# A change to a kernel

A Trainium2 kernel in raw Bass. Each change is traced through the code before it is run; then its result is given, and at the end why.

## The inputs

From the reference program:

~~~python
kernel_name = 'mk_recurrent_d1_jaxref_r4_9406a7'
_drawn_inputs = setup_inputs
def setup_inputs(seed: int=0):
    np.random.seed(seed)
    _w = jnp.asarray
    def _L0_attn_setup():
        import jax, jax.numpy as jnp
        import numpy as np
        import math
        EMBED_DIM = 256
        NUM_HEADS = 16
        HEAD_DIM = EMBED_DIM // NUM_HEADS
        key = jax.random.key(seed)
        ks = jax.random.split(key, 5)
        B, S, D = (2, 512, EMBED_DIM)
        s = 1.0 / math.sqrt(D)
        x = jax.random.normal(ks[0], (B, S, D), dtype=jnp.float32)
        W_qkv = jax.random.normal(ks[1], (3 * D, D), dtype=jnp.float32) * s
        b_qkv = jax.random.normal(ks[2], (3 * D,), dtype=jnp.float32) * 0.01
        W_out = jax.random.normal(ks[3], (D, D), dtype=jnp.float32) * s
        b_out = jax.random.normal(ks[4], (D,), dtype=jnp.float32) * 0.01
        return {'x': x, 'W_qkv': W_qkv, 'b_qkv': b_qkv, 'W_out': W_out, 'b_out': b_out}
    _L0_attn_in = _L0_attn_setup()
    def _L0_ffn_setup():
        import jax, jax.numpy as jnp
        import numpy as np
        B, S, H = (2, 1024, 256)
        I = 128
        E = 8
        TOPK = 2
        NGROUP = 2
        TOPK_GROUP = 1
        ROUTED_SCALE = 1.0
        def _silu(x):
            return x * jax.nn.sigmoid(x)
        key = jax.random.key(seed)
        ks = jax.random.split(key, 9)
        def w(k, shape, s=0.05):
            return jax.random.normal(k, shape, dtype=jnp.float32) * s
        return {'hidden_states': jax.random.normal(ks[0], (B, S, H), dtype=jnp.float32), 'router_weight': w(ks[1], (E, H)), 'correction_bias': w(ks[2], (E,)), 'w_gate': w(ks[3], (E, H, I)), 'w_up': w(ks[4], (E, H, I)), 'w_down': w(ks[5], (E, I, H)), 'sw_gate': w(ks[6], (H, I)), 'sw_up': w(ks[7], (H, I)), 'sw_down': w(ks[8], (I, H))}
    _L0_ffn_in = _L0_ffn_setup()
    _d = {'L0_attn_x': _L0_attn_in['x'], 'L0_attn_W_qkv': _L0_attn_in['W_qkv'], 'L0_attn_b_qkv': _L0_attn_in['b_qkv'], 'L0_attn_W_out': _L0_attn_in['W_out'], 'L0_attn_b_out': _L0_attn_in['b_out'], 'L0_ffn_router_weight': _L0_ffn_in['router_weight'], 'L0_ffn_correction_bias': _L0_ffn_in['correction_bias'], 'L0_ffn_w_gate': _L0_ffn_in['w_gate'], 'L0_ffn_w_up': _L0_ffn_in['w_up'], 'L0_ffn_w_down': _L0_ffn_in['w_down'], 'L0_ffn_sw_gate': _L0_ffn_in['sw_gate'], 'L0_ffn_sw_up': _L0_ffn_in['sw_up'], 'L0_ffn_sw_down': _L0_ffn_in['sw_down']}
    _x0 = _d['L0_attn_x']
    _d['L0_attn_x'] = jax.random.normal(jax.random.fold_in(jax.random.key(seed), 1), (4, 2048, 256), dtype=_x0.dtype)
    del _x0
    return _d
def setup_inputs(seed=0):
    import zlib
    import numpy as np
    out = dict(_drawn_inputs(seed))
    spreads = {}
    factors = {'L0_attn_b_qkv': 35.608,
     'L0_attn_b_out': 44.359,
     'L0_ffn_correction_bias': 14.972,
     'L0_ffn_router_weight': 3.602}
    for name, (base, spread) in spreads.items():
        noise = np.random.default_rng([zlib.crc32(name.encode()), seed]).standard_normal(out[name].shape)
        drawn = base * np.exp(spread * noise) if base else spread * noise
        out[name] = jnp.asarray(drawn.astype(out[name].dtype))
    for name, factor in factors.items():
        out[name] = (out[name] * factor).astype(out[name].dtype)
    return out
~~~

## The kernel

This version passes the check below. Parts that the changes do not touch are left out, as marked.

~~~python
import collections
import itertools
from contextlib import ExitStack
import numpy as np
import concourse.bass as bass
from concourse import mybir
ALU = mybir.AluOpType
ACT = mybir.ActivationFunctionType
AX = mybir.AxisListType
RMAX = bass.bass_isa.ReduceOp.max
F32 = mybir.dt.float32
BF16 = mybir.dt.bfloat16
# ... lines 13 to 15 left out
P = 128
B, S, D = 4, 2048, 256
H, HD = 16, 16
E, I = 8, 128
NE = E + 1
BH = B * H
DC = D // P
TB = 512
NBLK = B * S // TB
BPB = S // TB
TT = TB // P
# ... lines 27 to 37 left out
TILE_IN = 256
# ... lines 39 to 48 left out
XS = 2.0 ** 11
VW = 32
EXPERTS = (E, *range(E))
LIFT = 32.0
# ... lines 53 to 55 left out
QS = 2.0 ** 9
SCORE = QS * QS * HD ** 0.5
SLOPE_AT, POS_AT = 2.0 ** 15, 2.0 ** 5
SHIFT_AT_Q, SHIFT_AT_K = 2.0 ** 8, 2.0 ** 12
HALF = 64
# ... lines 61 to 204 left out
    def sb(self, name, shape, dt=F32):
        return self.ctx.enter_context(self.nc.sbuf_tensor(f"{name}_{self.tag}", shape, dt))
    def ps(self, name, shape, dt=F32):
        return self.ctx.enter_context(self.nc.psum_tensor(f"{name}_{self.tag}", shape, dt))
    def sem(self, name):
        handle = self.nc.alloc_semaphore(name=f"{name}_{self.tag}")
        self.held.append(handle)
        return handle
class Steps:
    def __init__(self, engine, sem, per):
        self.engine, self.sem, self.per = engine, sem, per
    def begin(self, turn):
        self.turn, self.k = turn, 0
    def __call__(self, ins):
        self.k += 1
        ins.then_inc(self.sem, 1)
# ... lines 221 to 223 left out
def tokens_stage(nc, a, keep):
    gate_all = keep["gate_all"]
    with ExitStack() as ctx:
        r = Room(nc, ctx, "tok", keep)
        ident = r.sb("ident", [P, P])
        head_sum = r.sb("head_sum", [P, DC, VW], BF16)
# ... lines 230 to 244 left out
        scale = r.sb("scale", [P, 3])
        undo = keep["undo"]
# ... lines 247 to 253 stand in the diff
        xT = r.sb("xT", [P, 2, 2, DC, TB], F16)
        stats = r.sb("stats", [P, TT, 6])
# ... lines 256 to 259 left out
        qk = r.sb("qk", [P, 2 * DC, TB])
        parts = r.sb("parts", [P, 4, 2, TB], F16)
        squares = r.sb("squares", [P, 3 * DC, TB], BF16)
        shift = r.sb("shift", [P, TB], F16)
# ... lines 264 to 266 left out
        stat, logits = keep["stat"], keep["logits"]
        T = r.ps("T", [P, DC, TB])
        GU = r.ps("GU", [P, 4, TB])
        VY = r.ps("VY", [P, 2, TB])
        PRODUCTS = [(c, w, x) for c in range(DC) for w, x in ((0, 0), (0, 1), (1, 0))]
# ... lines 272 to 277 stand in the diff
        xn_stored = [r.sem(f"xn_stored{n}") for n in range(2)]
        turned = r.sem("turned")
# ... lines 280 to 292 left out
        v_mm = r.sem("v_mm")
        logit_mm = r.sem("logit_mm")
        logit_out = r.sem("logit_out")
        own_mm = r.sem("own_mm")
        qk_out = r.sem("qk_out")
        v_out = r.sem("v_out")
        v_stored = r.sem("v_stored")
        part1 = r.sem("part1")
        part2 = r.sem("part2")
        squared = r.sem("squared")
        const_in = r.sem("const_in")
# ... lines 304 to 309 stand in the diff
        hid_ready = r.sem("hid_ready")
        down_mm = r.sem("down_mm")
# ... lines 312 to 316 left out
        for c in range(DC):
            rows = slice(c * P, (c + 1) * P)
            for n, (w, sw) in enumerate((("w_gate", "sw_gate"), ("w_up", "sw_up"))):
                gu_loads += [(raw_gu[:, c, n, 0:E, :], a[w][:, rows, :].rearrange("e p i -> p e i")),
# ... lines 321 to 327 stand in the diff
        ]
# ... lines 329 to 331 left out
        q_stack = keep["q_stack"].rearrange("(n r) s -> n r s", r=HALF)
        k_stack = keep["k_stack"].rearrange("(n r) s -> n r s", r=HALF)
        v_rows = keep["values"].rearrange("(n p) k -> p n k", p=P)
        block_rows = lambda rows, j: rows[j * TB:(j + 1) * TB, :].rearrange("(t p) d -> p t d", p=P)
        with nc.Block() as block:
            @block.sync
            def _(sp):
                def load_x(j):
                    sp.dma_start(x_raw[:, j % 3], block_rows(x_rows, j)).then_inc(x_in[j % 3], 16)
                def store_block(j):
                    b, g = divmod(j, BPB)
                    cols = slice(g * TB, (g + 1) * TB)
                    for k, m in enumerate(ORDER):
# ... lines 345 to 348 left out
                        for n, part in enumerate((0, 0, 1) if m < DC else (0, 1, 0)):
                            sp.dma_start(dst[:, n * HD + 1:(n + 1) * HD + 1, :], parts[:, k, part, :]).then_inc(parts_out[k], 16)
# ... lines 351 to 357 stand in the diff
                    sp.dma_start(block_rows(keep["xn"], j), x[:, j % 2]).then_inc(xn_stored[j % 2], 16)
                load_x(0)
                with nc.allow_non_contiguous_dma(reason="512 biases, once"):
                    for group, sem in ((first_loads, raw_in), (gu_loads[:4], raw_gu_in[0]), (gu_loads[4:], raw_gu_in[1]), (loads, loaded)):
# ... lines 362 to 365 left out
                for b in range(B):
                    sp.dma_start(q_stack[b * H:(b + 1) * H, BIAS:HALF, :], a["q_const"]).then_inc(const_in, 16)
                    sp.dma_start(k_stack[b * H:(b + 1) * H, BIAS:HALF, :], a["k_const"]).then_inc(const_in, 16)
# ... lines 369 to 373 left out
                sp.wait_ge(loaded, ALL_LOADED)
# ... lines 375 to 395 left out
                sp.wait_ge(shift_out, 16 * NBLK)
                sp.wait_ge(v_stored, 16 * NBLK)
                sp.wait_ge(const_in, 16 * 3 * B)
            @block.tensor
            def _(pe):
# ... lines 401 to 408 left out
                def chunks(j, ms):
                    for m in ms:
                        for k, (c, w, x) in enumerate(PRODUCTS):
                            mm = pe.matmul(GU[:, m, :], w_qkv[:, w, c, m * P:(m + 1) * P], xT[:, j % 2, x, c, :],
                                           start=(k == 0), stop=(k == len(PRODUCTS) - 1))
                        mm.then_inc(qk_mm, 1)
                def k_chunks(j):
                    pe.wait_ge(xT_high, 2 * j + 2)
# ... lines 417 to 422 stand in the diff
                    if j > 0:
                        pe.wait_ge(hid_ready, j)
                    chunks(j, ORDER[2:])
                def values(j):
                    if j > 0:
                        pe.wait_ge(y_out, j)
                    for t in range(TT):
                        for k, (c, w, x) in enumerate(PRODUCTS):
                            mm = pe.matmul(VY[:, t // 2, (t % 2) * D:(t % 2 + 1) * D], xT[:, j % 2, x, c, t * P:(t + 1) * P],
                                           w_qkv[:, w, c, 2 * D:3 * D], start=(k == 0), stop=(k == len(PRODUCTS) - 1))
                    mm.then_inc(v_mm, 1)
                def router(j):
                    pe.wait_ge(qk_out, 4 * j + 2)
                    for t in range(TT):
                        for k, (c, w, x) in enumerate(PRODUCTS):
                            mm = pe.matmul(GU[:, 3, t * E:(t + 1) * E], xT[:, j % 2, x, c, t * P:(t + 1) * P],
                                           w_r[:, w, c, :], start=(k == 0), stop=(k == len(PRODUCTS) - 1))
                    mm.then_inc(logit_mm, 1)
                def gate_up(j):
                    pe.wait_ge(qk_out, 4 * j + 4)
                    for n in range(2):
                        for k, (c, w, x) in enumerate(PRODUCTS):
                            mm = pe.matmul(GU[:, n, :], w_gu[:, w, c, n, E, :], xT[:, j % 2, x, c, :],
                                           start=(k == 0), stop=(k == len(PRODUCTS) - 1))
# ... lines 447 to 453 stand in the diff
                                           start=(c == 0), stop=(c == DC - 1))
                    mm.then_inc(own_mm, 1)
                def down(j):
                    pe.wait_ge(hid_ready, j + 1)
                    pe.wait_ge(v_out, j + 1)
                    for t in range(TT):
                        mm = pe.matmul(VY[:, t // 2, (t % 2) * D:(t % 2 + 1) * D], hid[:, t * P:(t + 1) * P],
                                       w_d[:, E, :], start=True, stop=True)
                    mm.then_inc(down_mm, 1)
# ... lines 463 to 467 left out
                for j in range(NBLK):
# ... lines 469 to 473 left out
                    if j == 0:
# ... lines 475 to 485 stand in the diff
                for n, (lo, hi) in enumerate(((0, 2), (2, 3))):
                    pool.wait_ge(peaked, n + 1)
                    nc.gpsimd.partition_all_reduce(power[:, lo:hi], peak[:, lo:hi], P, RMAX).then_inc(topped, 1)
                for j in range(NBLK):
                    for k, m in enumerate(ORDER):
                        pool.wait_ge(part1, 4 * j + k + 1)
                        nc.gpsimd.tensor_tensor(parts[:, k, 1, :], qk[:, m, :], parts[:, k, 0, :],
                                                ALU.subtract).then_inc(part2, 1)
            @block.scalar
            def _(act):
                def high(n, dst, src):
                    nc.scalar.activation(dst, src, ACT.Copy, scale=scale[:, n:n + 1]).then_inc(w_high, 1)
                def size(dst, src):
                    nc.scalar.activation(dst, src, ACT.Abs).then_inc(sized, 1)
                def root(j):
                    act.wait_ge(var_ready, j + 1)
                    nc.scalar.activation(std[:], var[:], ACT.Sqrt).then_inc(std_ready, 1)
                def split(j, k):
                    act.wait_ge(qk_out, 4 * j + k + 1)
                    if j > 0:
                        act.wait_ge(parts_out[k], 48 * j)
                    nc.scalar.copy(parts[:, k, 0, :], qk[:, ORDER[k], :]).then_inc(part1, 1)
                def square(j):
                    if j > 0:
                        act.wait_ge(own_mm, j)
                    nc.scalar.activation(squares[:, 0:2 * DC, :].rearrange("p c n -> p (c n)"),
                                         qk[:].rearrange("p c n -> p (c n)"), ACT.Square).then_inc(squared, 1)
                def take_logits(j):
                    act.wait_ge(logit_mm, j + 1)
                    nc.scalar.activation(logits[:, j * TT:(j + 1) * TT, :].rearrange("p t e -> p (t e)"), GU[:, 3, 0:TT * E],
                                         ACT.Copy, scale=undo[:, 1:2]).then_inc(logit_out, 1)
                def take_xT(j):
# ... lines 518 to 520 left out
                    for c in range(DC):
                        nc.scalar.activation(xT[:, j % 2, 0, c, :], T[:, c, :], ACT.Copy, scale=XS).then_inc(xT_high, 1)
                def gated(j):
                    act.wait_ge(gu_mm, j + 1)
# ... lines 525 to 534 stand in the diff
                size(size_r, raw_r.rearrange("p c n -> p (c n)"))
                for c in range(DC):
# ... lines 537 to 542 left out
                root(1)
                act.wait_ge(scaled, 2)
# ... lines 545 to 560 stand in the diff
                ln = Steps(dve, ln_step, 3)
                once = Steps(dve, r.sem("dve_once"), 8)
                once.begin(0)
                def peaks(n, sizes, count):
                    dve.wait_ge(sized, count)
                    return v.tensor_reduce(peak[:, n:n + 1], sizes, AX.X, ALU.max)
                def scales(lo, hi, n):
                    dve.wait_ge(topped, n + 1)
                    top, mask = power[:, lo:hi], 0x7F800000
                    once(v.tensor_scalar(top, top, 2.0 ** -96, None, ALU.max))
                    once(v.tensor_scalar(top.bitcast(I32), top.bitcast(I32), mask, None, ALU.bitwise_and))
                    v.tensor_scalar(undo[:, lo:hi], top, 2.0 ** -14 / XS, None, ALU.mult)
                    once(v.reciprocal(scale[:, lo:hi], top))
                    last = v.tensor_scalar(scale[:, lo:hi], scale[:, lo:hi], 2.0 ** 14, None, ALU.mult)
                    if n == 0:
                        once(last)
                        last = v.tensor_scalar(undo_q[:], undo[:, 0:1], QS, None, ALU.mult)
                    last.then_inc(scaled, 1)
                def low_part(n, w, raw):
                    dve.wait_ge(w_high, n + 1)
                    v.scalar_tensor_tensor(out=w[:, 1], in0=raw, scalar=scale[:, n:n + 1], in1=w[:, 0],
                                           op0=ALU.mult, op1=ALU.subtract).then_inc(w_low, 1)
                def ln_stats(j):
                    ln.begin(j)
                    dve.wait_ge(x_in[j % 3], 16 * (j // 3 + 1))
                    for t in range(TT):
                        last = v.bn_stats(stats[:, t, :], x_raw[:, j % 3, t, :])
                    ln(last)
                    v.memset(idle[:], 0.0)
                    for t in range(TT):
                        last = v.bn_aggr(mv[:, t, :], stats[:, t, :])
                    ln(last)
                    v.tensor_scalar(var[:], mv[:, :, 1], 1e-5, None, ALU.add).then_inc(var_ready, 1)
                def ln_apply(j):
# ... lines 595 to 599 left out
                    for t in range(TT):
                        ins = v.tensor_scalar(x[:, j % 2, t, :], x_raw[:, j % 3, t, :], mv[:, t, 0:1], rstd[:, t:t + 1], ALU.subtract, ALU.mult)
                    ins.then_inc(xn_ready, 1)
                    ln.end()
                def take_qk(j, k):
                    m = ORDER[k]
                    dve.wait_ge(qk_mm, 4 * j + k + 1)
# ... lines 607 to 631 stand in the diff
                    for c in range(DC):
                        dve.wait_ge(xT_high, 2 * j + c + 1)
                        ins = v.scalar_tensor_tensor(out=xT[:, j % 2, 1, c, :], in0=T[:, c, :], scalar=XS, in1=xT[:, j % 2, 0, c, :],
                                                     op0=ALU.mult, op1=ALU.subtract)
                    ins.then_inc(xT_low, 1)
                def gated(j):
# ... lines 638 to 650 stand in the diff
                peaks(1, size_r, 2).then_inc(peaked, 1)
                scales(0, 2, 0)
# ... lines 653 to 655 left out
                ln_stats(1)
# ... lines 657 to 659 left out
                once(half)
                v.tensor_tensor(peak[:, 2:3], peak[:, 2:3], peak[:, 3:4], ALU.max).then_inc(peaked, 1)
                scales(2, 3, 1)
                for c in range(DC):
# ... lines 664 to 666 left out
                    v.scalar_tensor_tensor(out=low, in0=flat_gu(c), scalar=scale[:, 2:3], in1=high,
                                           op0=ALU.mult, op1=ALU.subtract).then_inc(w_low, 1)
                dve.wait_ge(loaded, ALL_LOADED)
                v.tensor_scalar(b_qk[:], b_qk[:], QS, None, ALU.mult).then_inc(scaled, 1)
                dve.wait_ge(scaled, 3)
# ... lines 672 to 689 stand in the diff
    FOLDS = [0, *itertools.accumulate(len(c.folds) for c in CHUNKS)]
    NF = FOLDS[NC]
# ... lines 692 to 705 left out
    with ExitStack() as ctx:
# ... lines 707 to 709 left out
        V_raw = [r.sb(f"V_raw{n}", [P, KT, HD]) for n in range(2)]
        V = [r.sb(f"V{n}", [P, KT, VW]) for n in range(2)]
# ... lines 712 to 738 left out
        GU = r.ps("GU", [P, 2, TILE_IN])
# ... lines 740 to 743 left out
        earlier = r.sb("earlier", [P, P], BF16)
# ... lines 745 to 767 left out
        loaded = r.sem("loaded")
# ... lines 769 to 808 left out
        with nc.Block() as block:
            @block.sync
            def _(sp):
                def load_head(n):
                    par = n % 2
                    for dst, rows in ((K[par][0], k_rows), (Q[par], q_rows)):
                        for half in range(2):
                            sp.dma_start(dst[HALF * half:HALF * (half + 1), :], rows[n]).then_inc(stacks_in[par], 16)
# ... lines 817 to 819 left out
                def store(n):
                    par, width = n % 2, block_of(n % H)
                    sp.wait_ge(out_ready, n + 1)
                    for g in range(BPB):
                        dst = weighted[n].rearrange("r (j g c) -> r g j c", g=BPB, c=width)
                        sp.dma_start(dst[:, g], out[par][VW * g:VW * g + HD, :].rearrange("r (j c) -> r j c", c=width)).then_inc(o_out[par], 16)
                        line = keep["sums"][n + H:n + H + 1, :].rearrange("o (j g c) -> o g j c", g=BPB, c=width)
                        sp.dma_start(line[:, g], out[par][VW * g + HD:VW * g + SUMS, :].rearrange("r (j c) -> r j c", c=width)).then_inc(o_out[par], 16)
# ... lines 828 to 837 left out
                for dst, src in ((turn[:], a["turn"]), (decay[:], a["decay"]), (limit[:], a["limit"]), (ident[:], a["ident"])):
                    sp.dma_start(dst, src).then_inc(loaded, 16)
# ... lines 840 to 847 left out
                for n in range(3):
                    sp.dma_start(pair[:, n, :], keep["stats"][n * VW:n * VW + H, :]).then_inc(peaks_in, 16)
# ... lines 850 to 922 left out
            def _(pe):
# ... lines 924 to 989 left out
                def down(i):
                    pe.wait_ge(ff_hid, i + 1)
                    for t in range(2):
                        mm = pe.matmul(TY[:, t * D:(t + 1) * D], hid[:, t * P:(t + 1) * P], w[:, i % 3, WGU:WROW],
                                       start=True, stop=True)
                    mm.then_inc(ff_down, 1)
# ... lines 996 to 1022 left out
            def _(act):
# ... lines 1024 to 1030 left out
                for b in range(B):
                    for c, chunk in enumerate(CHUNKS):
# ... lines 1033 to 1037 left out
                        nc.scalar.activation(probs[chunk.step % DEPTH][:, chunk.base:chunk.base + chunk.width],
                                             SC[:, c % SLOTS, start:start + chunk.width], ACT.Exp, scale=1 / SCORE).then_inc(expd, 1)
# ... lines 1040 to 1042 left out
            def _(dve):
# ... lines 1044 to 1049 left out
                def stage_v(n):
                    dve.wait_ge(v_loaded[n % 2], 16 * (n // 2 + 1))
                    v.tensor_copy(V[n % 2][:, :, 0:HD], V_raw[n % 2][:]).then_inc(v_in, 1)
# ... lines 1053 to 1085 left out
                def gated(i):
                    dve.wait_ge(ff_tanh, i + 1)
                    dve.wait_ge(ff_gu, 2 * i + 2)
                    if i > 0:
                        dve.wait_ge(ff_down, i)
                    v.scalar_tensor_tensor(out=hid[:], in0=th[:], scalar=1.0, in1=GU[:, 0, :],
                                           op0=ALU.add, op1=ALU.mult).then_inc(ff_half, 1)
                    dve.wait_ge(ff_half, i + 1)
                    v.scalar_tensor_tensor(out=hid[:], in0=GU[:, 1, :], scalar=halve[:, 1:2], in1=hid[:],
                                           op0=ALU.mult, op1=ALU.mult).then_inc(ff_hid, 1)
# ... lines 1096 to 1108 left out
                def route():
# ... lines 1110 to 1128 left out
                    for g in range(2):
                        ins = v.tensor_tensor(choice[:, :, 4 * g:4 * g + 4], choice[:, :, 4 * g:4 * g + 4],
# ... lines 1131 to 1209 left out
                undo = keep["undo"][:, 2:3]
                v.tensor_scalar(halve[:, 0:1], undo, 0.5, None, ALU.mult)
                v.scalar_tensor_tensor(out=halve[:, 1:2], in0=undo, scalar=0.5, in1=undo, op0=ALU.mult, op1=ALU.mult)
                v.tensor_reduce(peaks[0:3 * VW, :], keep["stat"][0:3 * VW, :].rearrange("p (b g) -> p b g", b=B), AX.X, ALU.max)
                v.memset(peaks[3 * VW:P, :], 0.0).then_inc(peaked, 1)
                dve.wait_ge(v_ones, 1)
                dve.wait_ge(loaded, 64)
# ... lines 1217 to 1219 left out
                for n in range(BH):
# ... lines 1221 to 1223 left out
                    for i, c in enumerate(chunks):
# ... lines 1225 to 1236 left out
                        for tile in ff_due("hid", NC * b + c):
                            gated(tile)
# ... lines 1239 to 1249 left out
                steps(v.tensor_reduce(fine[:], least[:], AX.X, ALU.min))
# ... lines 1251 to 1258 left out
                steps(v.tensor_reduce(within[:], room[:], AX.X, ALU.min))
# ... lines 1260 to 1262 left out
def deliver_stage(nc, a, keep, out_dram):
    gate_all = keep["gate_all"]
    with ExitStack() as ctx:
# ... lines 1266 to 1277 stand in the diff
        gated = r.sem("gated")
        biased, weighed, done = r.sem("biased"), r.sem("weighed"), r.sem("done")
        stored = [r.sem(f"stored{n}") for n in range(2)]
        IN = 16 * (2 * DC + 1)
        heads = keep["weighted"].rearrange("(n r) q -> n r q", r=HD)
        results = out_dram.rearrange("b s d -> (b s) d")
        x_rows = a["x"].rearrange("b s d -> (b s) d")
        block_rows = lambda rows, j: rows[j * TB:(j + 1) * TB, :].rearrange("(t p) d -> p t d", p=P)
        with nc.Block() as block:
# ... lines 1287 to 1292 stand in the diff
                    cols = slice(u * TB, (u + 1) * TB)
                    if b > 0:
                        sp.wait_ge(done, j - BPB + 1)
                    for c in range(DC):
# ... lines 1297 to 1299 left out
                        sp.dma_start(per[:, u, c, :], line.unsqueeze(1).broadcast_to([8, HD, TB])).then_inc(block_in[u], 16)
                    sp.dma_start(x[:, u], block_rows(x_rows, j)).then_inc(block_in[u], 16)
            @block.scalar
            def _(act):
# ... lines 1304 to 1306 left out
                for j in range(NBLK):
                    tiles = gate_all[:, j * TT:(j + 1) * TT, :].rearrange("p t d -> p (t d)")
                    nc.scalar.activation(tiles, tiles, ACT.Silu).then_inc(gated, 1)
# ... lines 1310 to 1316 left out
            def _(pool):
                for j in range(NBLK):
                    b, u = divmod(j, BPB)
                    pool.wait_ge(block_in[u], IN * (b + 1))
# ... lines 1321 to 1333 stand in the diff
                                           w_o[:, c, :], start=(c == 0), stop=(c == DC - 1))
                    mm.then_inc(projected, 1)
            @block.vector
            def _(dve):
                v = nc.vector
                def scale(j):
# ... lines 1340 to 1342 left out
                def finish(j):
# ... lines 1344 to 1348 left out
                    v.tensor_tensor(yy, Z[:, j % 2].rearrange("p a (b d) -> p (a b) d", d=D),
                                    b_o[:].unsqueeze(1).broadcast_to([P, TT, D]), ALU.add).then_inc(biased, 1)
                    dve.wait_ge(gated, j + 1)
                    dve.wait_ge(biased, j + 1)
# ... lines 1353 to 1360 stand in the diff
                    finish(j)
def general_tokens_stage(nc, a, keep):
    x_all, gate_all = keep["x_all"], keep["gate_all"]
    with ExitStack() as ctx:
# ... lines 1365 to 1383 left out
        scale = r.sb("scale", [P, 3])
        undo = r.sb("undo", [P, 3])
# ... lines 1386 to 1388 left out
        b_v = r.sb("b_v", [P, D])
        b_c = r.sb("b_c", [P, E])
        b_o = r.sb("b_o", [P, D])
        gated_b = r.sb("gated_b", [P, 1, D])
        x = r.sb("x", [P, TT, D])
        v_block = r.sb("v_block", [P, H, TT, HD])
# ... lines 1395 to 1400 left out
        qk = r.sb("qk", [P, 2 * DC, TB])
        rest = r.sb("rest", [P, TB])
        parts = r.sb("parts", [P, 2, 3, TB], BF16)
        shift = r.sb("shift", [H, 3, TB], BF16)
# ... lines 1405 to 1418 left out
        T = r.ps("T", [P, DC, TB])
        GU = r.ps("GU", [P, 4, TB])
        Y = r.ps("Y", [P, 2, TB])
# ... lines 1422 to 1425 left out
        loaded = r.sem("loaded")
# ... lines 1427 to 1442 left out
        v_mm = r.sem("v_mm")
        logit_mm = r.sem("logit_mm")
        own_mm = r.sem("own_mm")
        qk_out = r.sem("qk_out")
        v_out = r.sem("v_out")
        v_stored = r.sem("v_stored")
# ... lines 1449 to 1454 left out
        own_ready = r.sem("own_ready")
        own_read = r.sem("own_read")
        shift_ready = r.sem("shift_ready")
        shift_out = r.sem("shift_out")
# ... lines 1459 to 1490 left out
        with nc.Block() as block:
            @block.sync
            def _(sp):
                def load_x(j):
                    sp.dma_start(x_all[:, bass.ds(j * TT, TT), :], x_rows[bass.ds(j * TB, TB), :].rearrange("(t p) d -> p t d", p=P)).then_inc(x_in, 16)
                def store_parts(b, g):
                    j = b * BPB + g
                    for k, m in enumerate(ORDER):
# ... lines 1499 to 1504 left out
                        if k == 0:
                            sp.wait_ge(v_out, j + 2)
                            sp.dma_start(v_rows[:, bass.ds(b * H, H), g * TT * HD:(g + 1) * TT * HD],
                                         v_block[:].rearrange("p h t d -> p h (t d)")).then_inc(v_stored, 16)
                    sp.wait_ge(shift_ready, j + 1)
                    for n in range(3):
                        sp.dma_start(shifts[bass.ds(b * H, H), n, g * TB:(g + 1) * TB], shift[:, n, :]).then_inc(shift_out, 16)
                load_x(0)
                with nc.allow_non_contiguous_dma(reason="512 biases, once"):
                    for group, sem in ((first_loads, raw_in), (gu_loads[:4], raw_gu_in[0]), (gu_loads[4:], raw_gu_in[1]), (loads, loaded)):
# ... lines 1515 to 1528 left out
                sp.wait_ge(shift_out, 16 + 48 * NBLK)
                sp.wait_ge(v_stored, 16 + 16 * NBLK)
            @block.tensor
            def _(pe):
                def gate_up(j, par, e):
                    if e < 2:
                        pe.wait_ge(qk_out, 4 * j + 4 - 2 * e)
# ... lines 1536 to 1542 left out
                def down(j, e):
                    pe.wait_ge(hid_ready, NE * j + e + 1)
                    if e == 0:
                        pe.wait_ge(sig, j + 1)
                    else:
                        pe.wait_ge(added, NE * j + e)
                    for t in range(TT):
                        mm = pe.matmul(Y[:, t // 2, (t % 2) * D:(t % 2 + 1) * D], hid[:, e % 2, t * P:(t + 1) * P],
                                       w_d[:, EXPERTS[e], :], start=True, stop=True)
                    mm.then_inc(down_mm, 1)
                def turn(j):
                    pe.wait_ge(xn_ready, j + 1)
                    pe.wait_ge(v_out, j + 1)
                    pe.wait_ge(own_read, j + 1)
# ... lines 1557 to 1570 left out
                def body(j, par, last):
# ... lines 1572 to 1576 left out
                    mm.then_inc(v_mm, 1)
# ... lines 1578 to 1585 left out
                    pe.wait_ge(loaded, ALL_LOADED)
# ... lines 1587 to 1612 left out
            def _(pool):
# ... lines 1614 to 1616 left out
                def split(j):
                    for k, m in enumerate(ORDER):
                        pool.wait_ge(part1, 4 * j + k + 1)
                        pool.wait_ge(qk_out, 4 * j + k + 1)
                        nc.gpsimd.tensor_tensor(rest[:], qk[:, m, :], parts[:, k % 2, 0, :],
                                                ALU.subtract).then_inc(rest_ready, 1)
                        pool.wait_ge(part2, 4 * j + k + 1)
                        pool.wait_ge(rest_ready, 4 * j + k + 1)
                        nc.gpsimd.tensor_tensor(parts[:, k % 2, 2, :], rest[:], parts[:, k % 2, 1, :],
                                                ALU.subtract).then_inc(part3, 1)
                        pool.wait_ge(part3, 4 * j + k + 1)
# ... lines 1628 to 1643 left out
            def _(act):
# ... lines 1645 to 1648 left out
                def root():
                    return nc.scalar.activation(std[:], var[:], ACT.Sqrt)
                def split(j, k):
                    act.wait_ge(qk_out, 4 * j + k + 1)
                    act.wait_ge(parts_out[k % 2], 96 * j + 48 * (k // 2) + 16)
                    nc.scalar.copy(parts[:, k % 2, 0, :], qk[:, ORDER[k], :]).then_inc(part1, 1)
                    act.wait_ge(rest_ready, 4 * j + k + 1)
                    nc.scalar.copy(parts[:, k % 2, 1, :], rest[:]).then_inc(part2, 1)
# ... lines 1657 to 1662 left out
                def body(j, par, last):
                    split(j, 0)
                    for e in range(NE):
                        act.wait_ge(gu_mm, NE * j + e + 1)
                        act.wait_ge(down_mm, NE * j + max(e - 1, 0) + 1)
                        nc.scalar.activation(hid[:, e % 2, :], GU[:, 2 * (e % 2), :], ACT.Silu,
                                             scale=undo[:, 2:3]).then_inc(silu, 1)
                        if e == 0:
                            act.wait_ge(logit_mm, j + 1)
                            nc.scalar.activation(score[:].rearrange("p t e -> p (t e)"), Y[:, 0, 0:TT * E], ACT.Sigmoid,
                                                 scale=undo[:, 1:2]).then_inc(sig, 1)
# ... lines 1674 to 1710 left out
            def _(dve):
# ... lines 1712 to 1714 left out
                once = Steps(dve, r.sem("dve_once"), 12)
# ... lines 1716 to 1734 left out
                def ln_stats(j):
                    ln.begin(j)
                    dve.wait_ge(x_in, 16 * (j + 1))
                    for t in range(TT):
                        last = v.bn_stats(stats[:, t, :], tile_of(j, t))
                    ln(last)
                    v.memset(idle[:], 0.0)
                    for t in range(TT):
                        last = v.bn_aggr(mv[:, t, :], stats[:, t, :])
                    ln(last)
                    v.tensor_scalar(var[:], mv[:, :, 1], 1e-5, None, ALU.add).then_inc(var_ready, 1)
                def ln_apply(j):
                    dve.wait_ge(std_ready, j + 1)
                    ln(v.reciprocal(rstd[:], std[:]))
                    for t in range(TT):
                        ins = v.tensor_scalar(x[:, t, :], tile_of(j, t), mv[:, t, 0:1], rstd[:, t:t + 1], ALU.subtract, ALU.mult)
                    ins.then_inc(xn_ready, 1)
                    ln.end()
                def rivals(j):
# ... lines 1754 to 1763 left out
                    for g in range(2):
                        ins = v.tensor_tensor(choice[:, :, 4 * g:4 * g + 4], choice[:, :, 4 * g:4 * g + 4],
# ... lines 1766 to 1780 left out
                def weigh(j, e):
                    dve.wait_ge(down_mm, NE * j + e + 1 + 1)
                    dve.wait_ge(added, NE * j + e)
                    for t in range(TT):
                        x = EXPERTS[e]
                        acc = gate_all[:, bass.ds(j * TT + t, 1), :].rearrange("p o d -> p (o d)")
                        ins = v.scalar_tensor_tensor(out=acc, in0=Y[:, t // 2, (t % 2) * D:(t % 2 + 1) * D],
                                                     scalar=comb[:, t, x:x + 1], in1=acc, op0=ALU.mult, op1=ALU.add)
                    ins.then_inc(added, 1)
                def shifts_of(j):
                    own = qk[0:H, DC, :]
                    dve.wait_ge(own_mm, j + 2)
                    v.tensor_scalar(own, T[0:H, 0, :], -1.0, -LIFT, ALU.mult, ALU.add).then_inc(own_read, 1)
                    dve.wait_ge(own_read, j + 2)
                    dve.wait_ge(shift_out, 48 * j + 16)
                    step(v.tensor_copy(shift[:, 0, :], own))
                    step(v.tensor_tensor(own, own, shift[:, 0, :], ALU.subtract))
                    step(v.tensor_copy(shift[:, 1, :], own))
                    v.tensor_tensor(shift[:, 2, :], own, shift[:, 1, :], ALU.subtract).then_inc(shift_ready, 1)
                def take_xT(j, par):
                    for c in range(DC):
                        dve.wait_ge(xT_high, 2 * j + c + 1)
                        ins = v.scalar_tensor_tensor(out=xT[:, par, 1, c, :], in0=T[:, c, :], scalar=XS, in1=xT[:, par, 0, c, :],
                                                     op0=ALU.mult, op1=ALU.subtract)
                    ins.then_inc(xT_low, 1)
                def body(j, par, last):
# ... lines 1807 to 1815 left out
                    for t in range(TT):
                        ins = v.scalar_tensor_tensor(out=v_block[:, :, t, :], scalar=undo[:, 0:1], op0=ALU.mult, op1=ALU.add,
# ... lines 1818 to 1820 left out
                    for e in range(NE):
# ... lines 1822 to 1830 left out
                        if e == 2:
                            dve.wait_ge(rest_ready, 4 * j + 2)
                            for c in range(DC):
                                ins = v.tensor_tensor(qk[:, DC + c, :], qk[:, c, :], qk[:, DC + c, :], ALU.mult)
# ... lines 1835 to 1883 left out
def general_load_stacks(engine, a, keep, n, Q, K, sem, shifted=True):
# ... lines 1885 to 1898 left out
def general_attention_stage(nc, a, keep, tag):
    SLOT, BACK = ring_slots()
    with ExitStack() as ctx:
# ... lines 1902 to 1919 left out
        loaded = r.sem("loaded")
# ... lines 1921 to 2120 left out
def general_maximum_stage(nc, a, keep):
    with ExitStack() as ctx:
# ... lines 2123 to 2133 left out
        T = r.ps("T", [P, TB])
        loaded, zeroed, stacks_in, k_turned = r.sem("loaded"), r.sem("zeroed"), r.sem("stacks_in"), r.sem("k_turned")
        scored, topped, turned, shift_out, step = (r.sem("scored"), r.sem("topped"), r.sem("turned"),
                                                   r.sem("shift_out"), r.sem("step"))
# ... lines 2138 to 2201 left out
def general_output_stage(nc, a, keep, out_dram):
    x_all, gate_all = keep["x_all"], keep["gate_all"]
    with ExitStack() as ctx:
        r = Room(nc, ctx, "genout", keep)
        w_o = r.sb("w_o", [P, DC, D])
        o = r.sb("o", [P, BPB, DC, TB])
        y = r.sb("y", [P, BPB, TT, D])
        Z = r.ps("Z", [P, 2, 2, TB])
        loaded = r.sem("loaded")
# ... lines 2211 to 2337 left out
~~~

## The check

Each version is built for the chip and then run in the instruction-level simulator with its race detector on. The run must end, and the outputs must be finite and agree with the reference within bounds. A version can fail by a data race, a semaphore race, a deadlock, NaN or inf, wrong values, a read of memory that it has not written, or a refusal by the build. The simulator fills memory that was never written with NaN and refuses most reads of bytes that still belong to an earlier tile. The race detector takes semaphore waits and drains, with what follows from them, as order. Queue order serves between TensorE's matmuls and transposes, except in the row-tile case below; on another engine it does not order a compute instruction's write after an earlier compute instruction's read, whatever the distance. It also counts as data races, when nothing orders them, two engines on one PSUM bank and 32-partition quadrant, reads included; two matmuls from different row tiles of one tiling mode into one bank and quadrant; and two Pool instructions in which different Q7 cores both read or both write the same 16 partitions, the cores being counted from each operand's start partition. A wait on an engine's compute instruction covers its earlier compute instructions. Most reads of SBUF or PSUM bytes last written under another tensor's name are refused, padding included.

## Change 1, to the kernel above

~~~diff
--- before.py
+++ after.py
@@ -247,7 +247,9 @@
         undo_q = r.sb("undo_q", [P, 1])
         w_d = r.sb("w_d", [P, NE, D])
         b_qk = r.sb("b_qk", [P, 2 * DC])
-        b_v = r.sb("b_v", [P, D])
+        one = r.sb("one", [P, 1])
+        spare = r.sb("spare", [P, 1])
+        lift = r.sb("lift", [P, 1])
         x_raw = r.sb("x_raw", [P, 3, TT, D])
         x = r.sb("x", [P, 2, TT, D])
         v_block = r.sb("v_block", [P, H, TT, HD])
@@ -272,6 +274,7 @@
         ORDER = (2, 3, 0, 1)
         loaded = r.sem("loaded")
         x_in = [r.sem(f"x_in{n}") for n in range(3)]
+        marks_set = r.sem("marks_set")
         var_ready = r.sem("var_ready")
         std_ready = r.sem("std_ready")
         xn_ready = r.sem("xn_ready")
@@ -304,6 +307,7 @@
         parts_out = [r.sem(f"parts_out{n}") for n in range(4)]
         own_ready = r.sem("own_ready")
         own_read = r.sem("own_read")
+        shift_ready = r.sem("shift_ready")
         shift_out = r.sem("shift_out")
         gu_mm = r.sem("gu_mm")
         silu = r.sem("silu")
@@ -321,7 +325,6 @@
                              (raw_gu[:, c, n, E, :], a[sw][rows, :])]
         loads = [
             (b_qk[:], a["b_qkv"].rearrange("(c p) -> p c", p=P)[:, 0:2 * DC]),
-            (b_v[:], a["b_qkv"].rearrange("(o n) -> o n", o=1)[:, 2 * D:3 * D].broadcast_to([P, D])),
             (head_sum[:].bitcast(U16), a["head_sum"]),
             (w_d[:, 0:E, :], a["w_down"].rearrange("e i h -> i e h")),
             (w_d[:, E, :], a["sw_down"]),
@@ -351,7 +354,7 @@
                     sp.wait_ge(v_out, j + 1)
                     sp.dma_start(v_rows[:, b * H:(b + 1) * H, g * TT * HD:(g + 1) * TT * HD],
                                  v_block[:].rearrange("p h t d -> p h (t d)")).then_inc(v_stored, 16)
-                    sp.wait_ge(own_read, j + 1)
+                    sp.wait_ge(shift_ready, j + 1)
                     sp.dma_start(q_stack[b * H:(b + 1) * H, 0, cols], shift[HALF:HALF + H, :]).then_inc(shift_out, 16)
                 def store_xn(j):
                     sp.wait_ge(xn_ready, j + 1)
@@ -417,6 +420,7 @@
                     pe.wait_ge(xT_low, j + 1)
                     if j > 0:
                         pe.wait_ge(own_read, j)
+                        pe.wait_ge(shift_ready, j)
                         pe.wait_ge(logit_out, j)
                     chunks(j, ORDER[:2])
                 def q_chunks(j):
@@ -447,7 +451,7 @@
                     mm.then_inc(gu_mm, 1)
                 def own(j):
                     pe.wait_ge(squared, j + 1)
-                    pe.wait_ge(own_ready, j + 1)
+                    pe.wait_ge(own_ready, DC * (j + 1))
                     for c in range(DC):
                         for n in range(3):
                             mm = pe.matmul(GU[n * VW:(n + 1) * VW, 2, :], head_sum[:, c, :], squares[:, n * DC + c, :],
@@ -475,11 +479,11 @@
                         pe.wait_ge(w_high, 2 + DC)
                         pe.wait_ge(w_low, 2 + DC)
                         pe.wait_ge(loaded, ALL_LOADED)
+                    own(j)
                     gate_up(j)
-                    own(j)
-                    down(j)
                     if j + 1 < NBLK:
                         k_chunks(j + 1)
+                    down(j)
             @block.gpsimd
             def _(pool):
                 nc.gpsimd.memset(zero[:], 0.0).then_inc(zeroed, 1)
@@ -525,10 +529,27 @@
                     if j > 0:
                         act.wait_ge(down_mm, j)
                     nc.scalar.activation(hid[:], GU[:, 0, :], ACT.Silu, scale=undo[:, 2:3]).then_inc(silu, 1)
+                def take_v(j):
+                    act.wait_ge(v_mm, j + 1)
+                    if j > 0:
+                        act.wait_ge(v_stored, 16 * j)
+                    for u in range(2):
+                        ins = nc.scalar.activation(v_block[:, :, 2 * u:2 * u + 2, :], VY[:, u, :].rearrange("p (t h d) -> p h t d", t=2, d=HD),
+                                                   ACT.Copy, scale=undo[:, 0:1])
+                    ins.then_inc(v_out, 1)
+                def shift_of(j):
+                    act.wait_ge(own_mm, j + 1)
+                    if j > 0:
+                        act.wait_ge(shift_out, 16 * j)
+                    nc.scalar.activation(shift[HALF:HALF + H, :], GU[HALF:HALF + H, 2, :], ACT.Identity, bias=lift[HALF:HALF + H, :],
+                                         scale=SHIFT_AT_Q / SCORE).then_inc(shift_ready, 1)
+                def warm_up():
+                    nc.scalar.activation(spare[:], one[:], ACT.Silu)
                 def keep_shared(j):
                     act.wait_ge(down_mm, j + 1)
                     nc.scalar.copy(gate_all[:, j * TT:(j + 1) * TT, :].rearrange("p t d -> p (t d)"),
                                    VY[:].rearrange("p a n -> p (a n)")).then_inc(y_out, 1)
+                act.wait_ge(marks_set, 1)
                 root(0)
                 act.wait_ge(raw_in, 16 * len(first_loads))
                 size(size_qkv, raw_qkv.rearrange("p c n -> p (c n)"))
@@ -545,16 +566,23 @@
                 for c in range(DC):
                     high(2, w_gu[:, 0, c].rearrange("p w e i -> p (w e i)"), flat_gu(c))
                 for j in range(NBLK):
-                    for k in range(4):
+                    if j + 2 < NBLK:
+                        root(j + 2)
+                        warm_up()
+                    for k in range(2):
+                        split(j, k)
+                    if j > 0:
+                        keep_shared(j - 1)
+                    for k in range(2, 4):
                         split(j, k)
                     square(j)
+                    take_v(j)
                     take_logits(j)
+                    shift_of(j)
                     if j + 1 < NBLK:
                         take_xT(j + 1)
-                    if j + 2 < NBLK:
-                        root(j + 2)
                     gated(j)
-                    keep_shared(j)
+                keep_shared(NBLK - 1)
             @block.vector
             def _(dve):
                 v = nc.vector
@@ -607,25 +635,14 @@
                     if j > 0:
                         dve.wait_ge(part2, 4 * j - 3 + k)
                         dve.wait_ge(squared, j)
-                        dve.wait_ge(own_ready, j)
+                        dve.wait_ge(own_ready, DC * j)
                     v.tensor_scalar(qk[:, m, :], GU[:, m, :], undo_q[:], b_qk[:, m:m + 1], ALU.mult, ALU.add).then_inc(qk_out, 1)
-                def products(j):
-                    dve.wait_ge(qk_out, 4 * j + 4)
+                def product(j, c):
+                    dve.wait_ge(qk_out, 4 * j + 3 + c)
                     if j > 0:
                         dve.wait_ge(own_mm, j)
-                    for c in range(DC):
-                        ins = v.scalar_tensor_tensor(out=squares[:, 2 * DC + c, :], in0=qk[:, c, :], scalar=-1.0,
-                                                     in1=qk[:, DC + c, :], op0=ALU.mult, op1=ALU.mult)
-                    ins.then_inc(own_ready, 1)
-                def take_v(j):
-                    dve.wait_ge(v_mm, j + 1)
-                    if j > 0:
-                        dve.wait_ge(v_stored, 16 * j)
-                    for t in range(TT):
-                        ins = v.scalar_tensor_tensor(out=v_block[:, :, t, :], scalar=undo[:, 0:1], op0=ALU.mult, op1=ALU.add,
-                                                     in0=VY[:, t // 2, (t % 2) * D:(t % 2 + 1) * D].rearrange("p (h d) -> p h d", d=HD),
-                                                     in1=b_v[:].rearrange("p (h d) -> p h d", d=HD))
-                    ins.then_inc(v_out, 1)
+                    v.scalar_tensor_tensor(out=squares[:, 2 * DC + c, :], in0=qk[:, c, :], scalar=-1.0,
+                                           in1=qk[:, DC + c, :], op0=ALU.mult, op1=ALU.mult).then_inc(own_ready, 1)
                 def take_xT(j):
                     if j > 1:
                         dve.wait_ge(gu_mm, j - 1)
@@ -638,13 +655,11 @@
                     dve.wait_ge(silu, j + 1)
                     v.scalar_tensor_tensor(out=hid[:], in0=GU[:, 1, :], scalar=undo[:, 2:3], in1=hid[:],
                                            op0=ALU.mult, op1=ALU.mult).then_inc(hid_ready, 1)
-                def shifts_of(j):
+                def largest(j):
                     dve.wait_ge(own_mm, j + 1)
-                    v.tensor_reduce(stat[0:3 * VW, j:j + 1], GU[0:3 * VW, 2, :], AX.X, ALU.max)
-                    if j > 0:
-                        dve.wait_ge(shift_out, 16 * j)
-                    v.tensor_scalar(shift[HALF:HALF + H, :], GU[HALF:HALF + H, 2, :], SHIFT_AT_Q / SCORE, -LIFT * SHIFT_AT_Q,
-                                    ALU.mult, ALU.add).then_inc(own_read, 1)
+                    v.tensor_reduce(stat[0:3 * VW, j:j + 1], GU[0:3 * VW, 2, :], AX.X, ALU.max).then_inc(own_read, 1)
+                v.memset(one[:], 1.0)
+                v.memset(lift[:], -LIFT * SHIFT_AT_Q).then_inc(marks_set, 1)
                 ln_stats(0)
                 ln_apply(0)
                 peaks(0, size_qkv, 1)
@@ -672,18 +687,21 @@
                 once.end()
                 ln_stats(2)
                 for j in range(NBLK):
-                    for k in range(4):
-                        take_qk(j, k)
-                    products(j)
-                    take_v(j)
+                    take_qk(j, 0)
+                    if j > 0:
+                        gated(j - 1)
+                    take_qk(j, 1)
                     if j + 2 < NBLK:
                         ln_apply(j + 2)
+                    if j + 3 < NBLK:
+                        ln_stats(j + 3)
+                    for c in range(DC):
+                        take_qk(j, 2 + c)
+                        product(j, c)
+                    largest(j)
                     if j + 1 < NBLK:
                         take_xT(j + 1)
-                    gated(j)
-                    shifts_of(j)
-                    if j + 3 < NBLK:
-                        ln_stats(j + 3)
+                gated(NBLK - 1)
 def attend_stage(nc, a, keep):
     CHUNKS, STEPS, AT = plan()
     NC, NS = len(CHUNKS), len(STEPS)
@@ -1266,12 +1284,15 @@
         r = Room(nc, ctx, "del", keep)
         w_o = r.sb("w_o", [P, DC, D])
         b_o = r.sb("b_o", [P, D])
+        b_v = r.sb("b_v", [P, DC])
+        b_v_wide = r.sb("b_v_wide", [P, DC, P])
         o = r.sb("o", [P, BPB, DC, TB])
         per = r.sb("per", [P, BPB, DC, TB])
         x = r.sb("x", [P, BPB, TT, D])
         y = r.sb("y", [P, 2, TT, D])
         Z = r.ps("Z", [P, 2, 2, TB])
         loaded = r.sem("loaded")
+        widened, carried, summed = r.sem("widened"), r.sem("carried"), r.sem("summed")
         block_in = [r.sem(f"block_in{n}") for n in range(BPB)]
         divided, scaled = r.sem("divided"), r.sem("scaled")
         projected = r.sem("projected")
@@ -1287,6 +1308,8 @@
             @block.sync
             def _(sp):
                 sp.dma_start(w_o[:], a["wT_out"].rearrange("(c p) n -> p c n", p=P)).then_inc(loaded, 16)
+                with nc.allow_non_contiguous_dma(reason="256 biases, once"):
+                    sp.dma_start(b_v[:], a["b_qkv"].rearrange("(c p) -> p c", p=P)[:, 2 * DC:3 * DC]).then_inc(loaded, 16)
                 sp.dma_start(b_o[:], a["b_out"].rearrange("(o n) -> o n", o=1).broadcast_to([P, D])).then_inc(loaded, 16)
                 for j in range(NBLK):
                     b, u = divmod(j, BPB)
@@ -1321,13 +1344,19 @@
                     nc.gpsimd.tensor_tensor(o[:, u, 1, :], o[:, u, 1, :], per[:, u, 1, :], ALU.mult).then_inc(divided, 1)
             @block.tensor
             def _(pe):
-                pe.wait_ge(loaded, 32)
+                pe.wait_ge(loaded, 48)
+                pe.wait_ge(widened, 1)
+                for c in range(DC):
+                    mm = pe.matmul(Z[:, 1, 1, 0:D], b_v_wide[:, c, :], w_o[:, c, :], start=(c == 0), stop=(c == DC - 1))
+                mm.then_inc(carried, 1)
                 for j in range(NBLK):
                     u = j % BPB
                     pe.wait_ge(divided, j + 1)
                     pe.wait_ge(scaled, j + 1)
                     if j > 1:
                         pe.wait_ge(biased, j - 1)
+                    elif j == 1:
+                        pe.wait_ge(summed, 1)
                     for t in range(TT):
                         for c in range(DC):
                             mm = pe.matmul(Z[:, j % 2, t // 2, t % 2 * D:(t % 2 + 1) * D], o[:, u, c, t * P:(t + 1) * P],
@@ -1353,8 +1382,12 @@
                     v.tensor_tensor(yy, yy, gate_all[:, j * TT:(j + 1) * TT, :], ALU.mult).then_inc(weighed, 1)
                     dve.wait_ge(weighed, j + 1)
                     v.tensor_tensor(yy, yy, x[:, u], ALU.add).then_inc(done, 1)
-                dve.wait_ge(loaded, 32)
+                dve.wait_ge(loaded, 48)
+                v.tensor_copy(b_v_wide[:], b_v[:].unsqueeze(2).broadcast_to([P, DC, P])).then_inc(widened, 1)
                 scale(0)
+                dve.wait_ge(carried, 1)
+                v.tensor_tensor(b_o[:], b_o[:], Z[:, 1, 1, 0:D], ALU.add).then_inc(summed, 1)
+                dve.wait_ge(summed, 1)
                 for j in range(NBLK):
                     if j + 1 < NBLK:
                         scale(j + 1)
~~~

### Trace

1. Hunks in order.
- `b_v` leaves SBUF and `loads`; new `one`, `spare`, `lift` ([P,1]); new semaphores `marks_set`, `shift_ready`.
- The SP store of `shift` waits on `shift_ready`, not `own_read`.
- PE: `k_chunks` adds `shift_ready >= j`; `own` waits `own_ready >= DC*(j+1)`; the order becomes own, gate_up, k_chunks(j+1), down.
- ACT gains `take_v` (no bias), `shift_of`, `warm_up` and a `marks_set` wait; `root(j+2)` moves up, `keep_shared` is delayed one block.
- DVE: `products` becomes `product(j, c)`; `take_v` goes; `shifts_of` shrinks to `largest`; two memsets; `gated` is delayed one block; layer norm moves earlier.
- Deliver stage: `b_v`, `b_v_wide`, `widened`, `carried`, `summed`; `loaded` goes 32 to 48; a bias matmul into `Z[:, 1, 1, 0:D]` is added to `b_o`.

2. PSUM map. `GU` is [P, 4, 512] fp32. Each `GU[:, m, :]` is 2048 bytes, one bank. `own(j)` writes `GU[n * VW:(n + 1) * VW, 2, :]` for n = 0, 1, 2: bank 2, partitions 0 to 95, quadrants 0, 1, 2. It ends with `mm.then_inc(own_mm, 1)`.

3. Readers of bank 2 after `own`. Before the change both reads sat in the DVE function `shifts_of`, so one engine made them. After the change:
- DVE `largest(j)`: `dve.wait_ge(own_mm, j + 1)`, then `tensor_reduce` over `GU[0:3 * VW, 2, :]`, partitions 0 to 95.
- ACT `shift_of(j)`: `act.wait_ge(own_mm, j + 1)`, then an activation reading `GU[HALF:HALF + H, 2, :]`, partitions 64 to 79.

Both include quadrant 2 (partitions 64 to 95) of bank 2. Does anything order them?

4. Is `largest(0)` ordered before `shift_of(0)`? That needs an ACT wait that follows from `own_read` or a later DVE instruction. ACT trip 0 waits on:
- `var_ready >= 3` (from `ln_stats(2)`, before the loop);
- `qk_out` 1 to 4 (from `take_qk`, before `largest(0)`);
- `v_mm >= 1` and `logit_mm >= 1`;
- `own_mm >= 1`; the `shift_out` wait is skipped at j = 0.

`router(0)` waits `qk_out >= 2`. `own(0)` waits `squared >= 1` and `own_ready >= 2`, which `product(0, 1)` posts just before `largest(0)`. The printed waits on `own_read` are only in `k_chunks(j + 1)`, which PE issues after `own(0)`. So `own_mm = 1` carries no knowledge of the reduce.

5. Is `shift_of(0)` ordered before `largest(0)`? `shift_ready` is waited on by SP and by `k_chunks` only. DVE waits in trip 0 before `largest(0)`: `qk_mm` 1 to 4, `qk_out`, the waits inside `ln_apply(2)` and `ln_stats(3)`, and `own_mm >= 1`. The ACT increments behind them are `std_ready` from `root(2)` and `squared` from `square(0)`, both earlier than `shift_of(0)` in ACT's stream. Part of `ln_apply`'s waits is left out. A wait there on anything after `shift_of(0)` could not be met, because `own(0)` needs `product(0, ·)`, which follows `ln_apply(2)`.

6. Finding. One increment, `own_mm = 1`, releases both reads, and no edge links them in either direction. The Trainium skill, page "PSUM — Partial Sum Buffer", states that two engines on one bank and quadrant collide, a ScalarE read with a VectorE read included, and whether or not they touch the same bytes. The check counts this pair as a data race. The pair recurs: at j = 7 both wait `own_mm >= 8`, and ACT's extra `shift_out >= 112` concerns block 6. At j = 15 both wait `own_mm >= 16`. The missing order does not depend on timing.

7. Could trip 0 deadlock before that point?
- ACT `root(0)` waits `marks_set >= 1`, posted by DVE's second memset at its start. That wait covers the earlier memset of `one`, so `one` and `lift` are written before `warm_up` and `shift_of` read them.
- DVE `take_qk(0, 0)` and `(0, 1)` need `qk_mm` 1 and 2. `ln_apply(2)` needs `root(2)`, first in ACT's trip, with `var_ready = 3` already posted.
- `product(0, 0)` waits `qk_out >= 3`. With `ORDER = (2, 3, 0, 1)` that covers m = 2, 3, 0, and it reads `qk[:, 0]` and `qk[:, 2]`. `product(0, 1)` waits for 4 and reads m = 1 and 3.
- `square(0)` follows `split(0, 3)`, whose wait `qk_out >= 4` covers all of `qk`.

The call sites of `q_chunks`, `values` and `router` in the PE loop are left out. On the printed waits trip 0 reaches `own_mm = 1`.

8. Later trips.
- `k_chunks(1)` waits `xT_high >= 4`, `xT_low >= 2`, `own_read >= 1`, `shift_ready >= 1`, `logit_out >= 1`. ACT issues `take_xT(1)` after `shift_of(0)` and DVE issues it after `largest(0)`; neither needs `k_chunks(1)`. Both bank 2 reads and the bank 3 read finish before the overwrite.
- DVE `take_qk(1, 0)` needs `qk_mm >= 5` from `k_chunks(1)`; then `gated(0)` needs `silu >= 1` and posts `hid_ready = 1`; `down(0)` waits for it after `k_chunks(1)`. This chain has no cycle.
- `values(1)` waits `y_out >= 1`. `keep_shared(0)` needs `down_mm >= 1` and follows `split(1, 1)`, which needs only `qk_out >= 6`. It precedes `take_v(1)`, so it can run.
- `own_ready` rises by 2 per block: `own(15)` waits 32 and `take_qk(15, k)` waits 30, both reachable.
- `gate_up(j)` writes banks 0 and 1 behind `qk_out >= 4j + 4`; `q_chunks(j+1)` waits `hid_ready`, which follows both reads of those banks.

9. `take_v` on ACT. The output `v_block[:, :, 2u:2u+2, :]` is [128, 16, 2, 16] and the input view `p h t d` has the same shape. Every later dim stays inside the partition row. `down(j)` waits `v_out >= j + 1` before overwriting `VY`, and the `v_stored >= 16j` wait moved along with the function. `warm_up` rewrites `spare` each trip with no wait of its own; the Trainium skill, page "PSUM — Partial Sum Buffer", gives the ScalarE queue as strict FIFO. Whether the detector accepts write after write there stays open, and its first repeat is in trip 1, after step 6.

10. Deliver stage. `loaded` gets three increments of 16, matching 48. The copy into `b_v_wide` follows DVE's wait and `widened` guards the matmul. `Z[:, 1, 1, 0:D]` is read behind `carried`, and j = 1 waits `summed` before reusing that bank; j = 0 uses `Z[:, 0]`. DVE's own `summed` wait precedes `finish`. The matmul forms the sum over k of `b_v[k] * w_o[k, n]`, which equals the dropped bias only if the normalised weights sum to one. The attention lines that decide this are left out.

11. Weighing. The unordered DVE and ACT reads of bank 2, quadrant 2, exist on every schedule and arise in block 0 of the first stage. The `spare` rewrite is only possible and comes later. A value error from the moved bias would show only at the final comparison. The forecast is a data race, reported as a PSUM bank conflict between `largest(0)` and `shift_of(0)`.

Verdict before the run: it fails with a data race (chance of passing: 4 in 100).

### Result

The version failed with a data race.

~~~text
PsumBankConflict: PSUM bank conflict (core 0): Activation READ(GU_tok) and the earlier DVE READ(GU_tok) both use PSUM bank 4, partitions 64-95, and nothing orders them: the earlier instruction is DVE instruction #87 and engine Activation is only synchronized with DVE instructions through #86.
Prior Instruction I-3301 : DVE TensorReduce wait:S[own_mm_tok]>=1 out=[dt.float32@stat_set:[[16, 96], [1, 1]]] in=[dt.float32@GU_tok_set+1024:[[2048, 96], [1, 512]]] op=AluOpType.max axis=AxisListType.X  update:S[own_read_tok]++1
Current Instruction I-2641 : ACT Activation wait:S[own_mm_tok]>=1 out=[dt.float16@shift_tok_set+32768:[[512, 16], [1, 512]]] in=[dt.float32@GU_tok_set+132096:[[2048, 16], [1, 512]], dt.float32@lift_tok_set+64:[[1, 16], [1, 1]], 0.000244140625, 0] func=ActivationFunctionType.Identity  update:S[shift_ready_tok]++1
~~~

## Trying a fix

Steps 3 to 6 found this fault: the ACT read at GU_tok_set+132096 is `shift_of(0)`, the earlier DVE read is `largest(0)`, both released by `own_mm_tok >= 1` in bank 4, partitions 64-95. A repair can order them; ACT waiting on `own_read` does so for every block.

~~~diff
--- before.py
+++ after.py
@@ -539,5 +539,5 @@
                     ins.then_inc(v_out, 1)
                 def shift_of(j):
-                    act.wait_ge(own_mm, j + 1)
+                    act.wait_ge(own_read, j + 1)
                     if j > 0:
                         act.wait_ge(shift_out, 16 * j)
~~~

`largest(j)` posts `own_read = j + 1` after its own `own_mm` wait, so the new wait orders both the matmuls and the DVE read before `shift_of(j)`. It should not deadlock: `largest(j)` needs nothing that ACT issues after `shift_of(j)`, and `take_xT(j + 1)` comes later on both engines. The remaining risk is a hidden fault: the earlier `ln_stats(j + 3)` against the left-out SP order, the `spare` rewrite, or the moved value bias. Chance of passing: 82 in 100.

The patched version passed the check.

The pass confirms that ordering the activation after the reduce removes the conflict, and it shows that the earlier `ln_stats(j + 3)`, the `spare` rewrite and the moved value bias satisfy this check; the patched version was not run on a chip. The patch cures the fault. It gives up only the overlap of the two reads, which the bank rule forbids. A wait on `shift_ready` in `largest` would be the other place.

## Why change 1 failed

The deciding rule is in the check and in the Trainium skill, page "PSUM — Partial Sum Buffer": two engines may not use one bank and quadrant at once, reads included. In the passing kernel both reads stood in `shifts_of` on the VectorE, so no second engine read the bank then. A chip would be harmed too when the reads overlap: that page reports a collision error and mostly wrong data for colliding readers (not run here).

The trace in hindsight. The forecast was right, and by the real cause. Step 6 decided it, after steps 4 and 5 found no order either way.

Step 4's "The printed waits on `own_read` are only in `k_chunks(j + 1)`" holds for the semaphore of `tokens_stage`; `shifts_of` and `turn` of `general_tokens_stage` wait on another semaphore of that name.

Step 8 is false in saying that `split(1, 1)` "needs only `qk_out >= 6`": for j > 0 `split` also waits `parts_out[k]`, here for 48, which the SP stores of block 0 post. Step 5's list of ACT increments is short: `k_chunks(0)` also waits `xT_high`, which ACT likely posts before its loop, in left-out lines, and PE waits `w_high` before `own(0)`, which ACT also posts before its loop. In step 9 `warm_up` does not run "each trip" but under `if j + 2 < NBLK`, in trips 0 to 13. None of these touches the finding.

Steps 5, 7 and 10 leaned on left-out lines: the waits of `ln_apply`, the PE call sites, the attention normalisation. The patched version keeps the `spare` rewrite and the moved `b_v` bias, so the check accepts both; that settles nothing about the chip.

To carry over. When a change moves one of two reads of a PSUM result to another engine, compare bank and 32-partition quadrant of both reads. If they share one, a common wait on the matmul's semaphore is not enough: one reader must be ordered after the other's completion.
